# A change to a kernel

A Trainium2 kernel in raw Bass. Each change is traced through the code before it is run; then its result is given, and at the end why.

## The inputs

From the reference program:

~~~python
kernel_name = 'mk_decoder_preln_d1_seqx_r8_916a0b'
~~~

The reference program's inputs, by name, type and shape:

~~~text
x: float32 [4, 256, 256]
ctx_512: float32 [4, 256, 64]
L0_attn_W_in: float32 [4640, 256]
L0_attn_conv_w: float32 [4352, 4]
L0_attn_conv_b: float32 [4352]
L0_attn_D: float32 [32]
L0_attn_z_bias: float32 [256]
L0_attn_W_out: float32 [256, 256]
L0_xattn_W: float32 [1, 128]
L0_xattn_b: float32 [1]
L0_ffn_Wr: float32 [256, 7]
L0_ffn_br: float32 [7]
L0_ffn_gate_bias: float32 [7]
L0_ffn_Wup: float32 [7, 256, 256]
L0_ffn_bup: float32 [7, 256]
L0_ffn_Wgate: float32 [7, 256, 256]
L0_ffn_bgate: float32 [7, 256]
L0_ffn_Wdown: float32 [7, 256, 256]
L0_ffn_bdown: float32 [7, 256]
L0_ffn_Wsu: float32 [256, 256]
L0_ffn_bsu: float32 [256]
L0_ffn_Wsg: float32 [256, 256]
L0_ffn_bsg: float32 [256]
L0_ffn_Wsd: float32 [256, 256]
L0_ffn_bsd: float32 [256]
~~~

## The kernel

This version passes the check below. Parts that the changes do not touch are left out, as marked.

~~~python
from contextlib import ExitStack
import concourse.bass as bass
from concourse import mybir
P = 128
F32 = mybir.dt.float32
F32R = mybir.dt.float32r
I32 = mybir.dt.int32
BF16 = mybir.dt.bfloat16
ALU = mybir.AluOpType
ACT = mybir.ActivationFunctionType
AX = mybir.AxisListType
NSEQ, SEQ, DM = 4, 256, 256
T = NSEQ * SEQ // P
HALF = 512
KD = DM // P
NH, HD, NS = 32, 8, 64
PAIRS = NH // 2
TAPS = 4
C_X, C_B = 0, DM
C_C = C_B + NH * NS
C_Z = C_C + NH * NS
C_A = C_Z + DM
ZA = DM + NH
NE = 8
NR = 7
TOPK = 2
EPS = 1e-5
ROOT_GUESS = 0x5F3759DF
P_SEM = 0.6
NEG = -1e30
CTX = 64
BLOCK = 16
STEP0, STEPS = 32, P // BLOCK - 1
def decoder_layer(nc, x, ctx_in, W_in, conv_w, conv_b, D, z_bias, W_out, xw, xb, Wr, br, gate_bias,
# ... lines 35 to 38 left out
    cum_dram = nc.dram_tensor("cum_dram", (3, NH * T, P), BF16, kind="Internal").ap()
    with ExitStack() as stack:
        def sb(name, shape, dt=F32):
            return stack.enter_context(nc.sbuf_tensor(name, shape, dt))
        def sem(name):
            return stack.enter_context(nc.semaphore(name))
        bank = [stack.enter_context(nc.psum_tensor(f"bank{i}", [P, HALF], F32)) for i in range(8)]
        ident = sb("ident", [P, P])
# ... lines 47 to 78 left out
        conv = [sb(f"conv{i}", [P, 2, T * P]) for i in range(2)]
        taps = [sb(f"taps{i}", [P, 2, TAPS]) for i in range(2)]
        tap_b = [sb(f"tap_b{i}", [P, 2]) for i in range(2)]
        cl = [sb(f"cl{i}", [STEP0 + STEPS, 2, P], BF16) for i in range(2)]
        cr = [sb(f"cr{i}", [STEP0 + STEPS, 2, T, P], BF16) for i in range(2)]
# ... lines 84 to 132 left out
        def f32(ap):
            return ap.bitcast(F32)
        def zgate(t):
            flat = (ew_raw[1], w_raw[1])[t // 6][:].rearrange("p a d -> p (a d)")
            return flat[:, DM * (t % 6):DM * (t % 6 + 1)]
# ... lines 138 to 140 left out
        cum_in = [sem(f"cum_in{i}") for i in range(2)]
# ... lines 142 to 149 left out
        w_turned, wth_done, wtl_done = sem("w_turned"), sem("wth_done"), sem("wtl_done")
# ... lines 151 to 159 left out
        proj_done, acc_first, tap_done = sem("proj_done"), sem("acc_first"), sem("tap_done")
        expo_done, exp_done, cb_done = sem("expo_done"), sem("exp_done"), sem("cb_done")
        g_done, masked, y_done = sem("g_done"), sem("masked"), sem("y_done")
        b_turned, b_read, st_done, st_read = sem("b_turned"), sem("b_read"), sem("st_done"), sem("st_read")
# ... lines 164 to 169 left out
        yz_done, yz_turned, yz_read = sem("yz_done"), sem("yz_turned"), sem("yz_read")
# ... lines 171 to 177 left out
        eh_done, el_done, down_done, acc_done = sem("eh_done"), sem("el_done"), sem("down_done"), sem("acc_done")
        def at_least(eng, s, n):
            if not isinstance(n, int) or n > 0:
                eng.wait_ge(s, n)
        def over_pairs(eng, body):
            body(1, 0, 1)
            with eng.Fori(1, PAIRS // 2 - 1) as k:
                body(2 * k, k, 0)
                body(2 * k + 1, k, 1)
            for n in range(PAIRS - 2, PAIRS + 1):
                body(n, n // 2, n % 2)
        def last(n, ahead):
            return isinstance(n, int) and n + ahead > PAIRS
        def over_experts(eng, body):
            for e in range(2):
                body(e, e // 2, e % 2)
            with eng.Fori(1, NE // 2 - 1) as k:
                body(2 * k, k, 0)
                body(2 * k + 1, k, 1)
            for e in range(NE - 2, NE):
                body(e, e // 2, e % 2)
        block = stack.enter_context(nc.Block())
        @block.sync
        def _(sp):
            def rows(w, m):
                if isinstance(m, int) and m == 0:
                    return w[C_X:C_B].rearrange("(j r) ... -> r j ...", j=2)
                return w[C_B:C_Z].rearrange("(j r) ... -> r j ...", j=2)[bass.ds(P * (m - 1), P)]
            def load_w(m, q):
                at_least(sp, w_turned, m - 1)
                sp.dma_start(w_raw[q][:], rows(W_in, m)).then_inc(w_in[q], 16)
            def load_taps(m, q):
                at_least(sp, tap_done, 12 * (m - 1))
                sp.dma_start(taps[q][:], rows(conv_w, m)).then_inc(taps_in[q], 16)
                for j in range(2):
                    sp.dma_start(tap_b[q][:, j:j + 1], rows(conv_b.unsqueeze(1), m)[:, j, :]).then_inc(taps_in[q], 16)
            def load_cum(m, q):
                at_least(sp, expo_done, 4 * (m - 2))
                for s in range(3):
                    sp.dma_start(cl[q][T * s:T * s + T, :, :],
                                 cum_dram[s, bass.ds(2 * T * (m - 1), 2 * T), :]
                                 .rearrange("(j t) k -> t j k", j=2)).then_inc(cum_in[q], 16)
                sp.dma_start(cr[q][24:27, :, :, :].rearrange("s j t k -> s (j t k)"),
                             cum_dram[:, bass.ds(2 * T * (m - 1), 2 * T), :]
                             .rearrange("s r k -> s (r k)")).then_inc(cum_in[q], 16)
            for i in range(2):
                sp.dma_start(xres[:, 4 * i:4 * i + 4, :], x_v[:, 4 * i:4 * i + 4, :]).then_inc(x_in[i], 16)
# ... lines 225 to 252 left out
            def body(n, k, q):
                if not last(n, 1):
                    load_cum(n + 1, 1 - q)
                if not last(n, 3):
                    load_w(n + 3, 1 - q)
                if not last(n, 2):
                    load_taps(n + 2, q)
            over_pairs(sp, body)
            def load_expert(e, q):
                at_least(sp, ewl_done, 3 * (e - 1))
                for j, w in enumerate((Wup, Wgate, Wdown)):
                    sp.dma_start(ew_raw[q][:, j, :].rearrange("p (k d) -> p k d", k=KD),
                                 w[bass.ds(e, 1), :, :].rearrange("e (k p) d -> p (e k) d", p=P)).then_inc(ew_in[q], 16)
# ... lines 266 to 271 left out
            load_expert(6, 0)
            at_least(sp, ewl_done, 3 * (NE - 2))
            for j, w in enumerate((Wsu, Wsg, Wsd)):
                sp.dma_start(ew_raw[1][:, j, :].rearrange("p (k d) -> p k d", k=KD),
# ... lines 276 to 281 left out
        def _(pool):
            steps = [0]
            def link(ins):
                steps[0] += 1
                ins.then_inc(const_chain, 1)
                pool.wait_ge(const_chain, steps[0])
            link(pool.memset(ident[:], 0.0))
            pool.affine_select(out=ident[:], in_=ident[:], compare_op=ALU.not_equal, fill=1.0,
                               base=0, pattern=[[-1, P]], channel_multiplier=1).then_inc(const_done, 1)
            link(pool.memset(neg_ones[:], -1.0))
# ... lines 292 to 301 left out
            for q in (1, 0):
                link(pool.memset(cl[q][:], 1.0))
                link(pool.memset(cr[q][0:STEP0, :, :, :], 0.0))
                link(pool.memset(cr[q][STEP0:STEP0 + STEPS, :, :, :], NEG))
                link(pool.affine_select(out=cl[q][STEP0:STEP0 + STEPS, :, :], in_=cl[q][STEP0:STEP0 + STEPS, :, :],
                                        compare_op=ALU.is_ge, fill=0.0, base=-BLOCK,
                                        pattern=[[0, 2], [1, P]], channel_multiplier=-BLOCK))
                step = cr[q][STEP0:STEP0 + STEPS, :, :, :]
                link(pool.affine_select(out=step, in_=step, compare_op=ALU.is_ge, fill=0.0, base=0,
                                        pattern=[[0, 2], [0, T], [1, P]], channel_multiplier=-BLOCK))
                link(pool.affine_select(out=step, in_=step, compare_op=ALU.is_ge, fill=0.0, base=BLOCK - 1,
                                        pattern=[[0, 2], [0, T], [-1, P]], channel_multiplier=BLOCK))
                rows = cr[q][0:STEP0, :, :, :]
                for s in range(3):
                    last_one = pool.affine_select(out=rows, in_=rows, compare_op=ALU.not_equal, fill=-1.0, base=-T * s,
# ... lines 317 to 320 left out
            def prepare(m, q):
                c0 = 2 * HD * (m - 1)
                pool.tensor_copy(xp[q][:].rearrange("p t j d -> p t (j d)"), xtok[:, :, bass.ds(c0, 2 * HD)])
                pool.tensor_copy(xs[q][:], xsd[:, :, bass.ds(c0, 2 * HD)]).then_inc(xp_done, 1)
            def by_head(ap):
                return ap.rearrange("p (h d) -> p h d", h=NH)
            pool.wait_ge(x_read, 4)
            pool.wait_ge(cexp_done, 2)
            for b in range(NSEQ):
                ins = pool.tensor_tensor(by_head(xsd[:, b, :]), by_head(xtok[:, 2 * b, :]),
                                         sdec[:, b, :].unsqueeze(2).to_broadcast([P, NH, HD]), ALU.mult)
            link(ins)
            prepare(1, 1)
            pool.wait_ge(small_in, 12 * 16)
            for t in range(T):
                ins = pool.tensor_tensor(by_head(y[:, t, :]), by_head(xtok[:, t, :]),
                                         db[:].unsqueeze(2).to_broadcast([P, NH, HD]), ALU.mult)
            ins.then_inc(y_init, 1)
            pool.wait_ge(za_read, 2 * T)
            pool.tensor_tensor(z[:], z[:], zb[:].unsqueeze(1).to_broadcast([P, T, DM]), ALU.add).then_inc(z_ready, 1)
            def body(n, k, q):
                for u in range(4):
                    pool.wait_ge(g_done, 4 * (n - 1) + u + 1)
                    g_v = g[u % 2][:].rearrange("p (i k) -> p i k", k=P)
                    pool.tensor_tensor(g_v, g_v, causal[:].unsqueeze(1).to_broadcast([P, 4, P]),
                                       ALU.mult).then_inc(masked, 1)
                    if isinstance(n, int) and n == PAIRS - 1:
                        for t in (2 * u, 2 * u + 1):
                            pool.wait_ge(zgate_done, t + 1)
                            pool.tensor_tensor(z[:, t, :], z[:, t, :], zgate(t), ALU.mult).then_inc(z_gated, 1)
                    if u == 1 and not last(n, 1):
                        at_least(pool, y_done, 4 * (n - 1))
                        prepare(n + 1, 1 - q)
                if isinstance(n, int) and n == PAIRS:
                    pool.wait_ge(sig_done, T)
                    pool.tensor_scalar(sig[:], sig[:], P_SEM / 2, P_SEM / 2, ALU.mult, ALU.add).then_inc(sig_scaled, 1)
            over_pairs(pool, body)
            def expert(e, k, q):
                if isinstance(e, int) and e == 0:
                    pool.wait_ge(misc_read, 2)
                pool.tensor_copy(eb[q][:], b_cols[:, bass.ds(e, 1), :, :].rearrange("p e a k -> p (e a) k")).then_inc(eb_done, 1)
                for v in range(4):
                    pool.wait_ge(uh_done, 4 * e + v + 1)
                    pool.tensor_tensor(ul[:, v, :], u32[:, v, :], f32(uh[:, v, :]),
                                       ALU.subtract).then_inc(ul_done, 1)
                for v in range(4):
                    pool.wait_ge(eh_done, 4 * e + v + 1)
                    pool.tensor_tensor(el[:, v, :], e32[:, v, :], f32(eh[:, v, :]),
                                       ALU.subtract).then_inc(el_done, 1)
            over_experts(pool, expert)
        @block.scalar
        def _(act):
            steps = [0]
            def link(ins):
                steps[0] += 1
                ins.then_inc(act_chain, 1)
                act.wait_ge(act_chain, steps[0])
            def split_turned(i, b):
                h, k = i % 4 // 2, i % 2
                act.wait_ge(ut_turned, i + 1)
                act.copy(uth[:, k, HALF * h:HALF * (h + 1)], bank[b][:]).then_inc(uth_done, 1)
            def split_w(m, q):
                act.wait_ge(w_turned, m + 1)
                at_least(act, proj_done, 4 * (m - 1))
                act.copy(parts[:, q, :], bank[6][:]).then_inc(wth_done, 1)
            def first_tap(m, k, q, u):
                act.wait_ge(proj_done, 4 * m + u + 1)
                if u == 0:
                    act.wait_ge(taps_in[q], 48 * (k + 1))
                j, h = u // 2, u % 2
                act.activation(conv[q][:, j, HALF * h:HALF * (h + 1)], bank[u % 2][:], ACT.Identity,
                               bias=tap_b[q][:, j:j + 1], scale=taps[q][:, j, TAPS - 1:TAPS]).then_inc(acc_first, 1)
            def normalise(c, tiles, rounds):
                act.wait_ge(norm_done, rounds)
                for i, t in enumerate(tiles):
                    act.activation(xn[:, t, :], xres[:, t, :], ACT.Identity, bias=nt1[:, c + i:c + i + 1],
                                   scale=rstd[:, c + i:c + i + 1]).then_inc(xn2_done, 1)
            def evacuate_za(t):
                act.wait_ge(za_done, t + 1)
                b = bank[2 + t % 4]
                act.copy(a_log[:, t, :], b[:, DM:ZA]).then_inc(za_read, 1)
                act.copy(z[:, t, :], b[:, 0:DM]).then_inc(za_read, 1)
# ... lines 403 to 449 left out
            act.copy(woT[:].rearrange("p k d -> p (k d)"), bank[5][:]).then_inc(misc_read, 1)
            def gate_of_z(u):
                act.wait_ge(z_ready, 1)
                for t in (2 * u, 2 * u + 1):
                    act.activation(zgate(t), z[:, t, :], ACT.Tanh, scale=0.5).then_inc(ztanh_done, 1)
                for t in (2 * u, 2 * u + 1):
                    act.wait_ge(ztanh_done, t + 1)
                    act.activation(zgate(t), zgate(t), ACT.Copy, bias=0.5, scale=0.5).then_inc(zgate_done, 1)
            def pairwise(u):
                act.wait_ge(pair_read, 3)
                for t in ((1, 3), (5, 7), (0, 2), (4, 6))[u]:
                    if t == 0:
                        act.wait_ge(sig_done, 4)
                    act.activation(sig[:, t, :], sig[:, t - t % 2, :], ACT.Tanh, scale=0.5,
                                   bias=si[:, t:t + 1]).then_inc(sig_done, 1)
            def copy_yz(k, half):
                act.wait_ge(yz_turned, 2 * k + half + 1)
                act.copy(yzT[:, k, HALF * half:HALF * (half + 1)], bank[(6, 7)[half] if k else half][:]).then_inc(yz_read, 1)
            def body(n, k, q):
                for u in range(4):
                    a, b = 4 * (n - 1) + u, u % 2
                    act.wait_ge(expo_done, a + 1)
                    at_least(act, g_done, a - 1)
                    act.activation(dec[b][:], bank[4 + b][:], ACT.Exp).then_inc(exp_done, 1)
                    if not last(n, 1):
                        if u == 0:
                            at_least(act, inter_done, n - 1)
                        first_tap(n + 1, k + (q + 1) // 2, 1 - q, u)
                    if u == 0:
                        act.wait_ge(b_turned, n)
                        at_least(act, st_done, n - 1)
                        act.copy(btok[:].rearrange("p b k -> p (b k)"), bank[6][:]).then_inc(b_read, 1)
                    if u == 1:
                        act.wait_ge(st_done, n)
                        at_least(act, inter_done, n - 1)
                        s_v = bank[6][:, 0:NSEQ * 2 * HD].rearrange("p (b j d) -> p b j d", b=NSEQ, j=2)
                        for j in range(2):
                            r = slice(NS * j, NS * (j + 1))
                            act.copy(state[r, :, j, :], s_v[r, :, j, :]).then_inc(st_read, 1)
                    if u == 2 and not last(n, 2):
                        split_w(n + 2, q)
                    if isinstance(n, int) and n == PAIRS - 2:
                        gate_of_z(u)
                    if isinstance(n, int) and n == PAIRS - 1:
                        pairwise(u)
                    if isinstance(n, int) and n == PAIRS and u == 1:
                        copy_yz(0, 0)
                        copy_yz(0, 1)
            def split_expert(e, q):
                for j in range(3):
                    act.copy(ewh[q][:, j, :, :].rearrange("p k d -> p (k d)"), ew_raw[q][:, j, :]).then_inc(ewh_done, 1)
            over_pairs(act, body)
            act.wait_ge(ew_in[0], 48)
            split_expert(0, 0)
            copy_yz(1, 0)
            copy_yz(1, 1)
            normalise(T, range(4), 3)
            split_turned(4, 4)
            split_turned(5, 5)
            def copy_logits(i):
                act.wait_ge(lg_done, i + 1)
                act.copy(lgT[:, HALF * i:HALF * (i + 1)], bank[4 + i][0:NE, :]).then_inc(lgT_read, 1)
            def expert(e, k, q):
                first = isinstance(e, int) and e == 0
                act.wait_ge(eb_done, e + 1)
                for v in range(4):
                    if first and v == 2:
                        split_turned(6, 6)
                        split_turned(7, 7)
                    if first and v % 2 == 0:
                        copy_logits(v // 2)
                    act.wait_ge(up_done, 4 * e + v + 1)
                    at_least(act, e_done, 4 * (e - 1) + v + 1)
                    act.activation(u32[:, v, :], bank[v][:], ACT.Identity,
                                   bias=eb[q][:, 0, v % 2:v % 2 + 1]).then_inc(up_read, 1)
# ... lines 525 to 527 left out
                if first:
                    act.wait_ge(pexp_in, 1)
                    act.activation(lg[:], lg[:], ACT.Exp).then_inc(pexp_done, 1)
                if not (isinstance(e, int) and e == NE - 1):
                    at_least(act, down_done, 4 * e)
                    act.wait_ge(ew_in[1 - q], 48 * (k + q + 1))
                    split_expert(e + 1, 1 - q)
                def round_e(v):
                    act.wait_ge(e_done, 4 * e + v + 1)
                    at_least(act, down_done, 4 * e)
                    act.copy(eh[:, v, :], e32[:, v, :]).then_inc(eh_done, 1)
                for v in range(4):
                    act.wait_ge(gate2_done, 4 * e + v + 1)
                    at_least(act, el_done, 4 * (e - 1) + v + 1)
                    act.activation(e32[:, v, :], bank[v][:], ACT.Silu,
                                   bias=eb[q][:, 1, v % 2:v % 2 + 1]).then_inc(silu2_done, 1)
# ... lines 544 to 552 left out
        def _(dve):
            steps = [0]
            def link(ins):
                steps[0] += 1
                ins.then_inc(dve_chain, 1)
                dve.wait_ge(dve_chain, steps[0])
            def moments(first, tiles, tile):
                for i, t in enumerate(tiles):
                    ins = dve.bn_stats(stats[:, first + i, :], tile(t))
                link(ins)
                for i in range(len(tiles)):
                    ins = dve.bn_aggr(mv[:, first + i, :], stats[:, first + i, :])
                link(ins)
            def inverse_roots(s):
                link(dve.tensor_scalar(var[:, s], mv[:, s, 1], EPS, None, ALU.add))
                link(dve.tensor_scalar(bits[:, s], var[:, s].bitcast(I32), 1, None, ALU.logical_shift_right))
                link(dve.tensor_scalar(rstd[:, s].bitcast(I32), bits[:, s], -1, ROOT_GUESS, ALU.mult, ALU.add))
                for _ in range(3):
                    link(dve.scalar_tensor_tensor(out=nt0[:, s], in0=rstd[:, s], scalar=-0.5, in1=rstd[:, s],
                                                  op0=ALU.mult, op1=ALU.mult))
                    link(dve.tensor_tensor(nt0[:, s], nt0[:, s], var[:, s], ALU.mult))
                    link(dve.scalar_tensor_tensor(out=rstd[:, s], in0=nt0[:, s], scalar=1.5, in1=rstd[:, s],
                                                  op0=ALU.add, op1=ALU.mult))
                dve.scalar_tensor_tensor(out=nt1[:, s], in0=mv[:, s, 0], scalar=-1.0, in1=rstd[:, s],
                                         op0=ALU.mult, op1=ALU.mult).then_inc(norm_done, 1)
            def normalise(first, tiles):
                for i, t in enumerate(tiles):
                    c = first + i
                    dve.tensor_scalar(xn[:, t, :], xres[:, t, :], mv[:, c, 0:1], rstd[:, c:c + 1],
                                      ALU.subtract, ALU.mult).then_inc(xn_done, 1)
            def rest_turned(i, b):
                h, k = i % 4 // 2, i % 2
                s = slice(HALF * h, HALF * (h + 1))
                dve.wait_ge(uth_done, i + 1)
                dve.tensor_tensor(utl[:, k, s], bank[b][:], f32(uth[:, k, s]), ALU.subtract).then_inc(utl_done, 1)
            def rest_w(m, q):
                dve.wait_ge(wth_done, m + 1)
                dve.tensor_tensor(parts[:, 2 + q, :], bank[6][:],
                                  f32(parts[:, q, :]), ALU.subtract).then_inc(wtl_done, 1)
            def other_taps(m, q, u, ds=range(1, TAPS)):
                j, h = u // 2, u % 2
                src = bank[u % 2][:].rearrange("p (b l) -> p b l", b=2)
                dst = conv[q][:, j, HALF * h:HALF * (h + 1)].rearrange("p (b l) -> p b l", b=2)
                if ds[0] == 1:
                    dve.wait_ge(acc_first, 4 * m + u + 1)
                for d in ds:
                    if d > 1:
                        dve.wait_ge(tap_done, 3 * (4 * m + u) + d - 1)
                    dve.scalar_tensor_tensor(
                        out=dst[:, :, d:SEQ], in0=src[:, :, 0:SEQ - d], scalar=taps[q][:, j, TAPS - 1 - d:TAPS - d],
                        in1=dst[:, :, d:SEQ], op0=ALU.mult, op1=ALU.add).then_inc(tap_done, 1)
            def from_x(t):
                dve.wait_ge(x_in[t // 4], 16)
                return xres[:, t, :]
            moments(0, range(T), from_x)
            inverse_roots(slice(0, T))
            normalise(0, range(4))
            rest_w(0, 0)
# ... lines 611 to 622 left out
            dve.scalar_tensor_tensor(out=neg_abs[:], in0=a_log[:], scalar=-1.0, in1=a_log[:],
                                     op0=ALU.mult, op1=ALU.min).then_inc(nabs_done, 1)
            other_taps(0, 0, 3)
            dve.wait_ge(sp_done, 1)
# ... lines 627 to 647 left out
            def read_y(n):
                dve.wait_ge(y_done, 4 * n)
                dve.wait_ge(inter_done, n)
                dve.tensor_tensor(yint[:], bank[7][:, 2 * T * HD:2 * T * HD + NSEQ * 2 * HD].rearrange("p (b j d) -> p b j d", b=NSEQ, j=2),
                                  ecum[:, :, bass.ds(2 * (n - 1), 2)].unsqueeze(3).to_broadcast([P, NSEQ, 2, HD]),
                                  ALU.mult).then_inc(y_step, 1)
                c0 = 2 * HD * (n - 1)
# ... lines 655 to 659 left out
                dve.tensor_tensor(odd, odd, yint[:].rearrange("p b j d -> p b (j d)"), ALU.add).then_inc(y_step, 1)
            def gate_y(k, half):
                if half == 0:
                    dve.wait_ge(z_gated, T)
                s, c = slice(4 * half, 4 * half + 4), slice(P * k, P * (k + 1))
                dve.tensor_tensor(y[:, s, c], y[:, s, c], z[:, s, c], ALU.mult).then_inc(yz_done, 1)
            def split_router():
                dve.wait_ge(small_in, 12 * 16)
                dve.memset(f32(wrh[:]), 0.0)
                link(dve.memset(f32(wrl[:]), 0.0))
                link(dve.tensor_copy(wrh[:, :, 0:NR], wr_raw[:, :, 0:NR]))
                dve.tensor_tensor(wrl[:, :, 0:NR], wr_raw[:, :, 0:NR], f32(wrh[:, :, 0:NR]),
                                  ALU.subtract).then_inc(wr_done, 1)
            def body(n, k, q):
                for u in range(4):
                    a, b = 4 * (n - 1) + u, u % 2
                    dve.wait_ge(exp_done, a + 1)
                    dve.wait_ge(cb_done, a + 1)
                    at_least(dve, y_done, a - 1)
                    dve.scalar_tensor_tensor(out=g[b][:], in0=dec[b][:], scalar=1.0, in1=bank[2 + b][:],
                                             op0=ALU.min, op1=ALU.mult).then_inc(g_done, 1)
                    if u == 0:
                        if not (isinstance(n, int) and n == 1):
                            other_taps(n, q, 3, (TAPS - 1,))
                            read_y(n - 1)
                    elif not last(n, 1):
                        other_taps(n + 1, 1 - q, u - 1, (TAPS - 1,))
                    if not last(n, 1):
                        other_taps(n + 1, 1 - q, u, range(1, TAPS - 1))
                    if u == 2 and not last(n, 2):
                        rest_w(n + 2, q)
                    if isinstance(n, int) and n == PAIRS:
                        if u == 0:
                            gate_y(0, 0)
                            gate_y(0, 1)
                        if u == 1:
                            split_router()
                if isinstance(n, int) and n == 1:
                    dve.wait_ge(y_init, 1)
            def rest_expert(e, q):
                for j in range(3):
                    dve.wait_ge(ewh_done, 3 * e + j + 1)
                    dve.tensor_tensor(ewl[q][:, j, :, :].rearrange("p k d -> p (k d)"), ew_raw[q][:, j, :],
                                      f32(ewh[q][:, j, :, :].rearrange("p k d -> p (k d)")), ALU.subtract).then_inc(ewl_done, 1)
            over_pairs(dve, body)
            rest_expert(0, 0)
            read_y(PAIRS)
            dve.wait_ge(y_step, 3 * PAIRS)
            gate_y(1, 0)
            gate_y(1, 1)
            def from_projection(t):
                dve.wait_ge(o_done, t // 2 + 1)
                return bank[t // 2][:, DM * (t % 2):DM * (t % 2 + 1)]
            def from_residual(t):
                dve.wait_ge(o_read, t + 1)
                return xres[:, t, :]
            def second_block(tiles):
                s = slice(tiles[0], tiles[-1] + 1)
                dve.wait_ge(norm_done, 2 + tiles[0] // 4)
                link(dve.tensor_scalar(nt0[:, s], rstd[:, s], 1 - P_SEM, 1.0, ALU.mult, ALU.add))
                link(dve.tensor_scalar(shift[:, s], nt1[:, s], 1 - P_SEM, None, ALU.mult))
                for t in tiles:
                    dve.scalar_tensor_tensor(out=xres[:, t, :], in0=from_projection(t), scalar=nt0[:, t:t + 1],
                                             in1=sig[:, t, :], op0=ALU.mult, op1=ALU.add).then_inc(o_read, 1)
            dve.wait_ge(sig_scaled, 1)
            moments(0, range(4), from_projection)
            inverse_roots(slice(0, 4))
            second_block(range(4))
            moments(T, range(4), from_residual)
            moments(4, range(4, 8), from_projection)
            inverse_roots(slice(4, 12))
            second_block(range(4, 8))
            moments(12, range(4, 8), from_residual)
            rest_turned(4, 4)
            rest_turned(5, 5)
            inverse_roots(slice(12, 16))
            normalise(12, range(4, 8))
            rest_turned(6, 6)
# ... lines 738 to 764 left out
            def accumulate(e):
                for t in range(T):
                    dve.wait_ge(down_done, 4 * e + t // 2 + 1)
                    dve.scalar_tensor_tensor(out=xres[:, t, :], in0=bank[4 + t // 2][:, DM * (t % 2):DM * (t % 2 + 1)],
                                             scalar=prob[:, t, bass.ds(e, 1)], in1=xres[:, t, :],
                                             op0=ALU.mult, op1=ALU.add).then_inc(acc_done, 1)
            def expert(e, k, q):
                first, second, final = (isinstance(e, int) and e == i for i in (0, 1, NE - 1))
                if second:
                    for t in range(T):
# ... lines 775 to 796 left out
        def _(pe):
            def three(dst, passes, n):
                for k in range(n):
                    for i, (left, right) in enumerate(passes(k)):
                        ins = pe.matmul(dst, left, right, start=(k == 0 and i == 0), stop=(k == n - 1 and i == 2))
                return ins
            def turn_w(m, k, q, waits):
                pe.wait_ge(w_in[q], 16 * (k + 1))
                waits()
                for j in range(2):
                    for d in range(KD):
                        c = (2 * j + d) * P
                        ins = pe.transpose(bank[6][:, c:c + P], w_raw[q][:, j, d * P:(d + 1) * P], ident[:])
                ins.then_inc(w_turned, 1)
            def project_pass(m, q, u, i):
                j, h, k = u // 2, u % 2, i // 3
                if i == 0:
                    if u == 0:
                        pe.wait_ge(wtl_done, m + 1)
                    if isinstance(m, int) and m == 0 and u < 2:
                        pe.wait_ge(utl_done, 2 * u + 2)
                    at_least(pe, tap_done, 3 * (4 * m + u - 1))
                w = (wth, wth, wtl)[i % 3][q][:, j, k, :]
                x_t = (uth, utl, uth)[i % 3][:, k, HALF * h:HALF * (h + 1)]
                ins = pe.matmul(bank[u % 2][:], w, x_t, start=(i == 0), stop=(i == 3 * KD - 1))
                if i == 3 * KD - 1:
                    ins.then_inc(proj_done, 1)
            def project(m, q, u):
                for i in range(3 * KD):
                    project_pass(m, q, u, i)
            def turn_tokens(i, b):
                h, k = i % 4 // 2, i % 2
                if i < 4:
                    pe.wait_ge((xn_done, xn2_done)[h], 4)
                else:
                    pe.wait_ge((xn2_done, xn_done)[h], 8)
                for t in range(4):
                    ins = pe.transpose(bank[b][:, t * P:(t + 1) * P], xn[:, 4 * h + t, k * P:(k + 1) * P], ident[:])
                ins.then_inc(ut_turned, 1)
# ... lines 836 to 838 left out
            for k in range(KD):
                for j in range(2):
                    pe.transpose(bank[4 + k][:, j * P:(j + 1) * P], wz_rawz[:, j, k * P:(k + 1) * P], ident[:])
                pe.transpose(bank[4 + k][:, DM:ZA], wz_rawa[:, k * P:(k + 1) * P], ident[0:NH, 0:NH]).then_inc(wz_turned, 1)
            for i in range(4):
                turn_tokens(i, i)
            turn_w(1, 0, 1, lambda: pe.wait_ge(wtl_done, 1))
            def project_za(t):
                if t == 0:
                    pe.wait_ge(wzl_done, KD)
                    pe.wait_ge(utl_done, 4)
                at_least(pe, za_read, 2 * (t - 3))
                s = slice(t * P, (t + 1) * P)
                three(bank[2 + t % 4][:, 0:ZA], lambda k: [(uth[:, k, s], wzh[:, k, :]), (uth[:, k, s], wzl[:, k, :]),
                                                           (utl[:, k, s], wzh[:, k, :])], KD).then_inc(za_done, 1)
# ... lines 854 to 874 left out
            for i in range(2):
                for t in range(4):
                    ins = pe.transpose(bank[(4, 7)[i]][0:CTX, t * P:(t + 1) * P], ctx_raw[:, 4 * i + t, :], ident[:])
                ins.then_inc(ctx_turned, 1)
            def turn_x(i):
                at_least(pe, x_read, i - 1)
                for t in range(2):
                    for c in range(2):
                        col = (2 * t + c) * P
                        ins = pe.transpose(bank[2 + i % 2][:, col:col + P],
                                           conv[0][:, c, (2 * i + t) * P:(2 * i + t + 1) * P], ident[:])
                ins.then_inc(x_turned, 1)
            pe.wait_ge(tap_done, 12)
            turn_x(0)
            turn_x(1)
# ... lines 890 to 892 left out
            for c in range(2):
                ins = pe.matmul(bank[4][:, c * P:(c + 1) * P], dts[:, 16 * c:16 * c + 16, :].rearrange("p h t -> p (h t)"),
                                neg_tri[:], start=True, stop=True)
            ins.then_inc(cumT_done, 1)
            project(1, 1, 1)
            turn_x(2)
            turn_x(3)
            pe.matmul(bank[7][:, 0:T * NH], neg_tri[:], dts[:].rearrange("p h t -> p (h t)"), start=True, stop=True)
            pe.matmul(bank[7][:, T * NH:2 * T * NH], neg_ones[:], dts[:].rearrange("p h t -> p (h t)"),
                      start=True, stop=True).then_inc(cum_done, 1)
            project(1, 1, 2)
            pe.wait_ge(x_read, 4)
            pe.wait_ge(misc_read, 1)
            pe.wait_ge(wj_done, 1)
            for i in range(2):
                pe.matmul(bank[2 + i][:], wj_rep[:], ctxT[:, HALF * i:HALF * (i + 1)], start=True, stop=True).then_inc(pair_done, 1)
            for t in range(T):
                ins = pe.matmul(bank[6][:, t:t + 1], ctxT[:, t * P:(t + 1) * P], wi_wj[:, 0:1], start=True, stop=True)
            ins.then_inc(pair_done, 1)
            project(1, 1, 3)
# ... lines 913 to 915 left out
            pe.wait_ge(cum_read, 1)
            def weigh(n, q, u, i):
                a = 4 * (n - 1) + u
                j, h, b = u // 2, u % 2, u % 2
                if i == 0:
                    pe.wait_ge(masked, a + 1)
                    if u == 0:
                        pe.wait_ge(xp_done, n)
                        at_least(pe, y_step, 3 * (n - 1) - 1)
                t = 4 * h + i
                c = (2 * t + j) * HD
                ins = pe.matmul(bank[7][:, c:c + HD], g[b][:, i * P:(i + 1) * P], xp[q][:, t, j, :],
                                start=True, stop=True)
                if i == 3:
                    ins.then_inc(y_done, 1)
            def new_state(n, q, i):
                if i == 0:
                    pe.wait_ge(b_read, n)
                    pe.wait_ge(xp_done, n)
                ins = pe.matmul(bank[6][:, i * 2 * HD:(i + 1) * 2 * HD], btok[:, i, :], xs[q][:, i, :],
                                start=True, stop=True)
                if i == NSEQ - 1:
                    ins.then_inc(st_done, 1)
            def from_state(n, q, i):
                if i == 0:
                    pe.wait_ge(st_read, 2 * n)
                c = 2 * T * HD + i * 2 * HD
                ins = pe.matmul(bank[7][:, c:c + 2 * HD], conv[q][:, 1, (2 * i + 1) * P:(2 * i + 2) * P],
                                state[:, i, :, :].rearrange("p j d -> p (j d)"), start=True, stop=True)
                if i == NSEQ - 1:
                    ins.then_inc(inter_done, 1)
            def weigh_before(n, q, u, tiles):
                for i in tiles:
                    if u == 2:
                        weigh(n, q, 1, i)
                    elif not (isinstance(n, int) and n == 1):
                        weigh(n - 1, 1 - q, 3, i)
            def turn_yz(k, half):
                pe.wait_ge(yz_done, 2 * k + half + 1)
                for t in range(4):
                    ins = pe.transpose(bank[(6, 7)[half] if k else half][:, t * P:(t + 1) * P],
                                       y[:, 4 * half + t, k * P:(k + 1) * P], ident[:])
                ins.then_inc(yz_turned, 1)
            def onto_o(i, k):
                for t in (2 * i, 2 * i + 1):
                    ins = pe.matmul(bank[i][:, DM * (t % 2):DM * (t % 2 + 1)], yzT[:, k, t * P:(t + 1) * P], woT[:, k, :],
                                    start=False, stop=(k == KD - 1 and t % 2 == 1))
                return ins
            def begin_o(i):
                pe.matmul(bank[i][:], ident[:], xres[:, 2 * i:2 * i + 2, :].rearrange("p t d -> p (t d)"),
                          start=True, stop=False)
                pe.wait_ge(yz_read, 2)
                onto_o(i, 0)
            def body(n, k, q):
                for u in range(4):
                    a = 4 * (n - 1) + u
                    j, h, b = u // 2, u % 2, u % 2
                    if u == 0:
                        pe.wait_ge(cum_in[q], 64 * (k + q))
                    at_least(pe, exp_done, a - 1)
                    pe.matmul(bank[4 + b][:], cl[q][:, j, :], cr[q][:, j, 4 * h:4 * h + 4, :].rearrange("p t k -> p (t k)"),
                              start=True, stop=True).then_inc(expo_done, 1)
                    if u == 1 and not last(n, 1):
                        project_pass(n + 1, 1 - q, u, 0)
                    if u < 2:
                        pe.wait_ge(tap_done, 12 * n + (9, 12)[u])
                    at_least(pe, g_done, a - 1)
                    r = slice(NS * j, NS * (j + 1))
                    for i in range(4):
                        s = slice((4 * h + i) * P, (4 * h + i + 1) * P)
                        ins = pe.matmul(bank[2 + b][:, i * P:(i + 1) * P], conv[q][r, 0, s], conv[q][r, 1, s],
                                        start=True, stop=True)
                    ins.then_inc(cb_done, 1)
                    for i in range(3 * KD):
                        if not last(n, 1):
                            if u % 2 == 0 and i == 0:
                                weigh_before(n, q, u, (0, 1))
                            if not (u == 1 and i == 0):
                                project_pass(n + 1, 1 - q, u, i)
                            if u % 2 == 0 and i == 0:
                                weigh_before(n, q, u, (2, 3))
                        elif u % 2 == 0 and i == 0:
                            weigh_before(n, q, u, range(4))
                        if i < 4 and u % 2:
                            weigh(n, q, u - 1, i)
                            if u == 1:
                                new_state(n, q, i)
                            else:
                                from_state(n, q, i)
                    if u == 0:
                        pe.wait_ge(wtl_done, min(n + 2, PAIRS + 1) if isinstance(n, int) else n + 2)
                        for i in range(NSEQ):
                            ins = pe.transpose(bank[6][:, i * P:(i + 1) * P], conv[q][:, 0, 2 * i * P:(2 * i + 1) * P], ident[:])
                        ins.then_inc(b_turned, 1)
                    if u == 2:
                        pe.wait_ge(st_read, 2 * n)
                        if not last(n, 2):
                            turn_w(n + 2, k + 1, q, lambda: None)
                    if isinstance(n, int) and n == PAIRS:
                        if u == 0:
                            turn_yz(0, 0)
                            turn_yz(0, 1)
                        if u == 1:
                            pe.wait_ge(yz_read, 2)
                            begin_o(0)
                        if u == 2:
                            begin_o(1)
                        if u == 3:
                            begin_o(2)
            over_pairs(pe, body)
            for i in range(4):
                weigh(PAIRS, 0, 3, i)
            begin_o(3)
            turn_yz(1, 0)
            turn_yz(1, 1)
            for i in range(4):
                pe.wait_ge(yz_read, 3 + i // 2)
                onto_o(i, 1).then_inc(o_done, 1)
            turn_tokens(4, 4)
            turn_tokens(5, 5)
            def up(e, q, tiles=range(4)):
                pe.wait_ge(ewl_done, 3 * (e + 1))
                for v in tiles:
                    n, m = v // 2, v % 2
                    s = slice(HALF * n, HALF * (n + 1))
                    c = slice(P * m, P * (m + 1))
                    at_least(pe, silu2_done, 4 * (e - 1) + v + 1)
                    if isinstance(e, int) and e == 0 and m == 0:
                        pe.wait_ge(utl_done, 6 + 2 * n)
                    three(bank[v][:], lambda k: [(ewh[q][:, 0, k, c], uth[:, k, s]), (ewh[q][:, 0, k, c], utl[:, k, s]),
                                                 (ewl[q][:, 0, k, c], uth[:, k, s])], KD).then_inc(up_done, 1)
            def gate(e, q, tiles=range(4)):
                for v in tiles:
                    n, m = v // 2, v % 2
                    c = slice(P * m, P * (m + 1))
                    pe.wait_ge(up_read, 4 * e + v + 1)
                    if m == 0:
                        pe.wait_ge(ul_done, 4 * e + 2 * n + 2)
                    three(bank[v][:], lambda k: [(ewh[q][:, 1, k, c], uh[:, 2 * n + k, :]),
                                                 (ewh[q][:, 1, k, c], ul[:, 2 * n + k, :]),
                                                 (ewl[q][:, 1, k, c], uh[:, 2 * n + k, :])], KD).then_inc(gate2_done, 1)
            def down(e, q):
                for t in range(T):
# ... lines 1059 to 1061 left out
                    if t % 2 == 0:
                        if isinstance(e, int) and e == 0:
                            pe.wait_ge(bdn_read, t + 2)
                        at_least(pe, acc_done, T * (e - 1) + t + 2)
                    s = slice((t % 4) * P, (t % 4 + 1) * P)
                    ins = three(bank[4 + t // 2][:, DM * (t % 2):DM * (t % 2 + 1)],
                                lambda k: [(eh[:, 2 * n + k, s], ewh[q][:, 2, k, :]), (eh[:, 2 * n + k, s], ewl[q][:, 2, k, :]),
# ... lines 1069 to 1071 left out
            def logits(i):
                pe.wait_ge(wr_done, 1)
                pe.wait_ge(utl_done, 6 + 2 * i)
                s = slice(HALF * i, HALF * (i + 1))
                three(bank[4 + i][0:NE, :], lambda k: [(wrh[:, k, :], uth[:, k, s]), (wrh[:, k, :], utl[:, k, s]),
                                                       (wrl[:, k, :], uth[:, k, s])], KD).then_inc(lg_done, 1)
            def turn_logits():
                pe.wait_ge(lgT_read, 2)
                for t in range(T):
                    ins = pe.transpose(bank[6][:, t * 8:(t + 1) * 8], lgT[:, t * P:(t + 1) * P], ident[0:NE, 0:NE])
                ins.then_inc(gate_done, 1)
            def turn_prob():
                pe.wait_ge(prob_done, 1)
                for i in range(2):
                    for t in range(4):
                        ins = pe.transpose(bank[4 + i][0:NE, t * P:(t + 1) * P], prob[:, 4 * i + t, :], ident[:])
                    ins.then_inc(prob_turned, 1)
            def down_biases():
                pe.wait_ge(prob_read, 2)
                for i in range(4):
                    for t in range(2):
                        tt = 2 * i + t
                        ins = pe.matmul(bank[4 + i][:, DM * t:DM * (t + 1)], probT[:, tt * P:(tt + 1) * P], bd[:],
                                        start=True, stop=True)
                    ins.then_inc(bdn_done, 1)
            def expert(e, k, q):
                if isinstance(e, int) and e == 0:
                    logits(0)
                    up(0, 0, range(2))
# ... lines 1101 to 1108 left out
                    down_biases()
                else:
                    up(e, q)
                    down(e - 1, 1 - q)
# ... lines 1113 to 1115 left out
_INS = ['x', 'ctx_512', 'L0_attn_W_in', 'L0_attn_conv_w', 'L0_attn_conv_b', 'L0_attn_D', 'L0_attn_z_bias',
# ... lines 1117 to 1119 left out
_OUTS = [((NSEQ, SEQ, DM), 'float32')]
def kernel(**inputs):
# ... lines 1122 to 1127 left out
    for name in _INS:
        a = _np.ascontiguousarray(inputs[name])
        arrays[f"in_{name}_dram"] = a
        args.append(nc.dram_tensor(f"in_{name}_dram", a.shape, _mybir.dt.from_np(a.dtype), kind="ExternalInput").ap())
    for i, (shape, dtype) in enumerate(_OUTS):
        dt = _mybir.dt.from_np(_np.dtype(dtype))
        args.append(nc.dram_tensor(f"out_{i}_dram", shape, dt, kind="ExternalOutput").ap())
# ... lines 1135 to 1139 left out
~~~

## The check

Each version is built for the chip and then run in the instruction-level simulator with its race detector on. The run must end, and the outputs must be finite and agree with the reference within bounds. A version can fail by a data race, a semaphore race, a deadlock, NaN or inf, wrong values, a read of memory that it has not written, or a refusal by the build. The simulator fills memory that was never written with NaN and refuses most reads of bytes that still belong to an earlier tile.

## Change 1, to the kernel above

~~~diff
--- before.py
+++ after.py
@@ -344,8 +344,9 @@
                     g_v = g[u % 2][:].rearrange("p (i k) -> p i k", k=P)
                     pool.tensor_tensor(g_v, g_v, causal[:].unsqueeze(1).to_broadcast([P, 4, P]),
                                        ALU.mult).then_inc(masked, 1)
-                    if isinstance(n, int) and n == PAIRS - 1:
-                        for t in (2 * u, 2 * u + 1):
+                    if isinstance(n, int) and PAIRS - 2 <= n < PAIRS and 1 <= 4 * (n - PAIRS + 2) + u <= 4:
+                        v = (u - 1) % 4
+                        for t in (2 * v, 2 * v + 1):
                             pool.wait_ge(zgate_done, t + 1)
                             pool.tensor_tensor(z[:, t, :], z[:, t, :], zgate(t), ALU.mult).then_inc(z_gated, 1)
                     if u == 1 and not last(n, 1):
@@ -492,9 +493,8 @@
                         gate_of_z(u)
                     if isinstance(n, int) and n == PAIRS - 1:
                         pairwise(u)
-                    if isinstance(n, int) and n == PAIRS and u == 1:
-                        copy_yz(0, 0)
-                        copy_yz(0, 1)
+                    if isinstance(n, int) and n == PAIRS and 1 <= u <= 2:
+                        copy_yz(0, u - 1)
             def split_expert(e, q):
                 for j in range(3):
                     act.copy(ewh[q][:, j, :, :].rearrange("p k d -> p (k d)"), ew_raw[q][:, j, :]).then_inc(ewh_done, 1)
@@ -688,12 +688,10 @@
                         other_taps(n + 1, 1 - q, u, range(1, TAPS - 1))
                     if u == 2 and not last(n, 2):
                         rest_w(n + 2, q)
-                    if isinstance(n, int) and n == PAIRS:
-                        if u == 0:
-                            gate_y(0, 0)
-                            gate_y(0, 1)
-                        if u == 1:
-                            split_router()
+                    if isinstance(n, int) and n == PAIRS - 1 and u >= 2:
+                        gate_y(0, u - 2)
+                    if isinstance(n, int) and n == PAIRS and u == 1:
+                        split_router()
                 if isinstance(n, int) and n == 1:
                     dve.wait_ge(y_init, 1)
             def rest_expert(e, q):
@@ -957,45 +955,56 @@
                                        y[:, 4 * half + t, k * P:(k + 1) * P], ident[:])
                 ins.then_inc(yz_turned, 1)
             def onto_o(i, k):
+                if k == 0:
+                    pe.wait_ge(yz_read, i // 2 + 1)
                 for t in (2 * i, 2 * i + 1):
                     ins = pe.matmul(bank[i][:, DM * (t % 2):DM * (t % 2 + 1)], yzT[:, k, t * P:(t + 1) * P], woT[:, k, :],
                                     start=False, stop=(k == KD - 1 and t % 2 == 1))
                 return ins
             def begin_o(i):
+                if i < 2:
+                    pe.wait_ge(yz_read, i + 1)
                 pe.matmul(bank[i][:], ident[:], xres[:, 2 * i:2 * i + 2, :].rearrange("p t d -> p (t d)"),
                           start=True, stop=False)
-                pe.wait_ge(yz_read, 2)
-                onto_o(i, 0)
+            def exponents(n, k, q, u):
+                j, h, b = u // 2, u % 2, u % 2
+                if u == 0:
+                    pe.wait_ge(cum_in[q], 64 * (k + q))
+                at_least(pe, exp_done, 4 * (n - 1) + u - 1)
+                pe.matmul(bank[4 + b][:], cl[q][:, j, :], cr[q][:, j, 4 * h:4 * h + 4, :].rearrange("p t k -> p (t k)"),
+                          start=True, stop=True).then_inc(expo_done, 1)
+            def b_dot_c(n, q, u):
+                j, h, b = u // 2, u % 2, u % 2
+                if u < 2:
+                    pe.wait_ge(tap_done, 12 * n + (9, 12)[u])
+                at_least(pe, g_done, 4 * (n - 1) + u - 1)
+                r = slice(NS * j, NS * (j + 1))
+                for i in range(4):
+                    s = slice((4 * h + i) * P, (4 * h + i + 1) * P)
+                    ins = pe.matmul(bank[2 + b][:, i * P:(i + 1) * P], conv[q][r, 0, s], conv[q][r, 1, s],
+                                    start=True, stop=True)
+                ins.then_inc(cb_done, 1)
+            def turn_b(n, q):
+                pe.wait_ge(wtl_done, min(n + 2, PAIRS + 1) if isinstance(n, int) else n + 2)
+                for i in range(NSEQ):
+                    ins = pe.transpose(bank[6][:, i * P:(i + 1) * P], conv[q][:, 0, 2 * i * P:(2 * i + 1) * P], ident[:])
+                ins.then_inc(b_turned, 1)
             def body(n, k, q):
+                if isinstance(n, int) and n == PAIRS:
+                    last_pair(n, k, q)
+                    return
                 for u in range(4):
-                    a = 4 * (n - 1) + u
-                    j, h, b = u // 2, u % 2, u % 2
-                    if u == 0:
-                        pe.wait_ge(cum_in[q], 64 * (k + q))
-                    at_least(pe, exp_done, a - 1)
-                    pe.matmul(bank[4 + b][:], cl[q][:, j, :], cr[q][:, j, 4 * h:4 * h + 4, :].rearrange("p t k -> p (t k)"),
-                              start=True, stop=True).then_inc(expo_done, 1)
-                    if u == 1 and not last(n, 1):
+                    exponents(n, k, q, u)
+                    if u == 1:
                         project_pass(n + 1, 1 - q, u, 0)
-                    if u < 2:
-                        pe.wait_ge(tap_done, 12 * n + (9, 12)[u])
-                    at_least(pe, g_done, a - 1)
-                    r = slice(NS * j, NS * (j + 1))
-                    for i in range(4):
-                        s = slice((4 * h + i) * P, (4 * h + i + 1) * P)
-                        ins = pe.matmul(bank[2 + b][:, i * P:(i + 1) * P], conv[q][r, 0, s], conv[q][r, 1, s],
-                                        start=True, stop=True)
-                    ins.then_inc(cb_done, 1)
+                    b_dot_c(n, q, u)
                     for i in range(3 * KD):
-                        if not last(n, 1):
-                            if u % 2 == 0 and i == 0:
-                                weigh_before(n, q, u, (0, 1))
-                            if not (u == 1 and i == 0):
-                                project_pass(n + 1, 1 - q, u, i)
-                            if u % 2 == 0 and i == 0:
-                                weigh_before(n, q, u, (2, 3))
-                        elif u % 2 == 0 and i == 0:
-                            weigh_before(n, q, u, range(4))
+                        if u % 2 == 0 and i == 0:
+                            weigh_before(n, q, u, (0, 1))
+                        if not (u == 1 and i == 0):
+                            project_pass(n + 1, 1 - q, u, i)
+                        if u % 2 == 0 and i == 0:
+                            weigh_before(n, q, u, (2, 3))
                         if i < 4 and u % 2:
                             weigh(n, q, u - 1, i)
                             if u == 1:
@@ -1003,29 +1012,44 @@
                             else:
                                 from_state(n, q, i)
                     if u == 0:
-                        pe.wait_ge(wtl_done, min(n + 2, PAIRS + 1) if isinstance(n, int) else n + 2)
-                        for i in range(NSEQ):
-                            ins = pe.transpose(bank[6][:, i * P:(i + 1) * P], conv[q][:, 0, 2 * i * P:(2 * i + 1) * P], ident[:])
-                        ins.then_inc(b_turned, 1)
+                        turn_b(n, q)
                     if u == 2:
                         pe.wait_ge(st_read, 2 * n)
                         if not last(n, 2):
                             turn_w(n + 2, k + 1, q, lambda: None)
-                    if isinstance(n, int) and n == PAIRS:
-                        if u == 0:
-                            turn_yz(0, 0)
-                            turn_yz(0, 1)
-                        if u == 1:
-                            pe.wait_ge(yz_read, 2)
-                            begin_o(0)
-                        if u == 2:
-                            begin_o(1)
-                        if u == 3:
-                            begin_o(2)
+            def last_pair(n, k, q):
+                exponents(n, k, q, 0)
+                b_dot_c(n, q, 0)
+                weigh_before(n, q, 0, range(4))
+                turn_b(n, q)
+                exponents(n, k, q, 1)
+                turn_yz(0, 0)
+                b_dot_c(n, q, 1)
+                exponents(n, k, q, 2)
+                b_dot_c(n, q, 2)
+                turn_yz(0, 1)
+                begin_o(0)
+                for i in range(4):
+                    weigh(n, q, 0, i)
+                    new_state(n, q, i)
+                exponents(n, k, q, 3)
+                b_dot_c(n, q, 3)
+                begin_o(1)
+                for i in range(4):
+                    weigh(n, q, 1, i)
+                onto_o(0, 0)
+                pe.wait_ge(st_read, 2 * n)
+                for i in range(4):
+                    weigh(n, q, 2, i)
+                    from_state(n, q, i)
+                onto_o(1, 0)
+                begin_o(2)
+                for i in range(4):
+                    weigh(n, q, 3, i)
+                onto_o(2, 0)
+                begin_o(3)
+                onto_o(3, 0)
             over_pairs(pe, body)
-            for i in range(4):
-                weigh(PAIRS, 0, 3, i)
-            begin_o(3)
             turn_yz(1, 0)
             turn_yz(1, 1)
             for i in range(4):
~~~

### Trace

1. The hunks in diff order.
   - Pool `body`: the gating of `z[:, t, :]` by `zgate(t)` (`zgate_done`, `z_gated`) moves from n = 15, u = 0..3 to n = 14, u = 1..3 and n = 15, u = 0.
   - Scalar `body`: `copy_yz(0, 0)` stays at n = 16, u = 1, and `copy_yz(0, 1)` moves to u = 2 (banks 0 and 1, `yzT`, `yz_turned`, `yz_read`).
   - Vector `body`: `gate_y(0, half)` moves to n = 15, u = 2 and 3 (`z_gated`, `yz_done`, `y`). `split_router` stays at n = 16, u = 1.
   - Tensor: `onto_o` and `begin_o` get new `yz_read` waits, and `begin_o` no longer calls `onto_o`. `exponents`, `b_dot_c` and `turn_b` become functions, and `body` hands n = 16 to `last_pair`.
   - Tensor `last_pair`: a new order of banks 0 to 7 work for pair 16. The tail after `over_pairs` loses `weigh(PAIRS, 0, 3, i)` and `begin_o(3)`.

2. Loop counts. PAIRS = 16, so `over_pairs` gives n = 1 (k 0, q 1), then the device loop k = 1..6 with n = 2..13, then n = 14 (k 7, q 0), 15 (k 7, q 1) and 16 (k 8, q 0). Inside the device loop n is no int, so the `isinstance` tests skip it. `last_pair` is defined after `body` but before `over_pairs(pe, body)`, so the name resolves. `last(n, 1)` is false for n ≤ 15, so dropping those tests in `body` changes nothing there.

3. Pool gating. The value 4*(n - 14) + u is 1, 2, 3 at n = 14, u = 1..3, giving v = 0, 1, 2. It is 4 at n = 15, u = 0, giving v = (-1) % 4 = 3. All eight tiles are gated once, in order.
   Does Pool wait for something behind itself? `gate_of_z(u)` runs on the Scalar engine at the end of n = 14, step u. Pool at u = 1 needs `zgate_done` 2, from Scalar step u = 0. Pool at n = 15, u = 0 needs 8, from Scalar n = 14, u = 3. Each `masked` increment comes before the gating of its step, so the Tensor engine is not held by the current one. The `z` write follows the tanh read because `zgate_done` comes after it. This closes.

4. Vector `gate_y(0, 0)` at n = 15, u = 2 waits `z_gated` ≥ 8. Pool reaches 8 after n = 15, u = 0, which needs only `g_done` 57 and Scalar's n = 14. Columns 0..127 of `y` belong to pairs 1..8 (16 columns each), last added by `read_y(8)`, long before. So `yz_done` reaches 2 during n = 15, before `last_pair` needs it. It closes.

5. Banks 0 and 1 before the transposes of `last_pair`. `b_dot_c(16, q, 0)` waits `tap_done` 12*16 + 9 = 201. Since 3*(4*16 + 3) = 201, the taps for u = 0, 1, 2 are done and bank 0 is free. `turn_yz(0, 0)` comes after that. `b_dot_c(16, q, 1)` waits 204, so bank 1 is free before `turn_yz(0, 1)`. No bank overlap here.

6. The early part of `last_pair`, with numbers (a = 60..63).
   - `exponents` u = 0 waits `cum_in[0]` 64*8 and `exp_done` 59. `b_dot_c` u = 0 waits `g_done` 59. `weigh_before(16, q, 0, range(4))` runs `weigh(15, 1, 3, i)` and brings `y_done` to 60. `turn_b` waits `wtl_done` 17 and brings `b_turned` to 16.
   - `exponents` u = 1 waits `exp_done` 60. `turn_yz(0, 0)` brings `yz_turned` to 1. `b_dot_c` u = 1 waits `tap_done` 204, which Vector gives at n = 16, u = 0 by `other_taps(n, q, 3, (TAPS - 1,))`.
   - `exponents` u = 2 waits `exp_done` 61, from Scalar n = 16, u = 0. `b_dot_c` u = 2 waits `g_done` 61, from Vector u = 0. `turn_yz(0, 1)` brings `yz_turned` to 2.
   All of these can be met, so the Tensor engine reaches `begin_o(0)`.

7. `begin_o(0)` begins with `if i < 2: pe.wait_ge(yz_read, i + 1)`, which is `yz_read` ≥ 1. Who makes that first increment, and can it run now?
   `yz_read` is raised only by `copy_yz`, and the first call is `copy_yz(0, 0)` on Scalar at n = 16, u = 1. The call stands at the end of the step, after the block `if u == 1: act.wait_ge(st_done, n)`, the wait on `inter_done` and the two state copies. So before it comes `st_done` ≥ 16.

8. Who raises `st_done` to 16? In the printed lines only `new_state`, at `if i == NSEQ - 1: ins.then_inc(st_done, 1)`, once per pair. Pairs 1..15 bring it to 15. The sixteenth comes from `new_state(n, q, i)` in `last_pair`, in the loop directly after `begin_o(0)`:
   `turn_yz(0, 1)` / `begin_o(0)` / `for i in range(4): weigh(n, q, 0, i); new_state(n, q, i)`.
   Could an omitted line give an extra `st_done`? `new_state` is defined after the omitted Tensor setup lines, and the pair loop's printed waits, `st_done` n and `st_read` 2*n with two `st_read` per pair, fit exactly one increment per pair.

9. Could Scalar reach `copy_yz(0, 0)` another way? The Scalar `body` is printed whole, and its stream is sequential. At u = 0 it copies `btok` (`b_turned` 16, `st_done` 15) and goes on. At u = 1 it runs the exponential, then stops at `st_done` ≥ 16. The Tensor stream is held at `yz_read` ≥ 1, and the Trainium skill has that engine pulling only weight loads ahead, with matmuls in program order; the wait itself stands in its instruction stream in any case. So the cycle is: Tensor `begin_o(0)` waits for Scalar `copy_yz(0, 0)`, which waits for Tensor `new_state(16)`, which stands after `begin_o(0)`.
   In the version before, `new_state` of step u = 1 ran ahead of `pe.wait_ge(yz_read, 2)`, so the cycle was absent.

10. The remaining places, briefly. `begin_o(i)` for i ≥ 2 writes banks 2 and 3, whose g reads are ordered by `masked` for u = 2 and 3 through `weigh`. The first matmul has `start=True` over the whole bank and `onto_o` has `start=False`, so accumulation would stand. `onto_o(0, 0)` and `onto_o(1, 0)` wait `yz_read` 1, and 2 and 3 wait 2, which matches the halves of `yzT`. These lie behind the block and cannot be met first.

11. Weighing. The steps up to `begin_o(0)` show no unordered access in the moved code. The cycle of steps 7 to 9 does not depend on timing: both waits have their only producers behind each other. Forecast: the run stops in pair 16 with the Tensor engine on `yz_read` and the Scalar engine on `st_done`.

Verdict before the run: it deadlocks (chance of passing: 3 in 100).

### Result

The version deadlocked.

~~~text
DeadlockException: Deadlock detected!
simulate(): machine quiescent with 21 timeline(s) still parked — deadlock:
  core 0 I-1031: parked on SemWait { wait: SyncWait { sync_type: semaphore, id: 164, ant_name: Some("st_done"), wait_mode: sem_ge_imm, wait_value: Some(16), wait_reg: None }, receive_overhead_ns: 4 }
  core 0 I-1929: parked on SemWait { wait: SyncWait { sync_type: semaphore, id: 157, ant_name: Some("exp_done"), wait_mode: sem_ge_imm, wait_value: Some(63), wait_reg: None }, receive_overhead_ns: 11 }
  core 0 I-3434: parked on SemWait { wait: SyncWait { sync_type: semaphore, id: 179, ant_name: Some("yz_read"), wait_mode: sem_ge_imm, wait_value: Some(1), wait_reg: None }, receive_overhead_ns: 29 }
  core 0 I-4358: parked on SemWait { wait: SyncWait { sync_type: semaphore, id: 192, ant_name: Some("ewl_done"), wait_mode: sem_ge_reg, wait_value: None, wait_reg: Some("SP_tmp_257") }, receive_overhead_ns: 0 }
  core 0 I-511: parked on SemWait { wait: SyncWait { sync_type: semaphore, id: 159, ant_name: Some("g_done"), wait_mode: sem_ge_imm, wait_value: Some(63), wait_reg: None }, receive_overhead_ns: 35 }
[cut]
~~~

## Trying a fix

Steps 7 to 9 found this fault. I-3434, parked on `yz_read` 1, is the Tensor wait in `begin_o(0)`; I-1031, parked on `st_done` 16, is the Scalar wait before `copy_yz(0, 0)`. The repair must issue `new_state(16)` before that call. The list is cut.

~~~diff
--- before.py
+++ after.py
@@ -1029,8 +1029,8 @@
                 b_dot_c(n, q, 2)
                 turn_yz(0, 1)
-                begin_o(0)
                 for i in range(4):
                     weigh(n, q, 0, i)
                     new_state(n, q, i)
+                begin_o(0)
                 exponents(n, k, q, 3)
                 b_dot_c(n, q, 3)
~~~

`new_state` needs `b_read` 16, and `weigh(n, q, 0, i)` needs `masked` 61 and `y_step` 44; none depends on `yz_read`. `st_done` 16 then frees `copy_yz(0, 0)`. `begin_o(1)` needs `yz_read` 2, whose Scalar step asks only for `expo_done` 63, `g_done` 61 and `yz_turned` 2, all issued earlier. Bank 0 still starts before `onto_o(0, 0)`. The remaining risk is a hidden race from the earlier gating or in left-out lines; it looks small. Chance of passing: 90 in 100.

The patched version passed the check.

The run confirms that the moved call cures the wait cycle; the patched version was not run on a chip. The patch gives up the placement of `begin_o(0)` ahead of the `weigh` and `new_state` loop and keeps the rest of the change. The cause's "must issue `new_state(16)` before that call" is too strong: `copy_yz(0, u - 1)` could instead stand behind Scalar's exponential, ahead of `act.wait_ge(st_done, n)`.

## Why change 1 failed

The deciding rule comes from the code: each engine's waits block its own stream, so two waits whose producers stand behind each other can never both be met. In the original kernel `new_state` ran inside step u = 1 before `pe.wait_ge(yz_read, 2)`, which protected the same Scalar order. A chip would likewise hang, since these are real semaphore waits (not run there).

The trace in hindsight. The forecast was right, and steps 7 to 9 decided it. The message names both waits among the parked ones, and the patched version passed once `new_state` stood ahead of `begin_o(0)`.

The recounted values agree with the code: 201 and 204 for `tap_done`, 17 for `wtl_done`, 57 for `g_done` at Pool's move, 59 to 61 for `exp_done`.

Step 8's doubt about an extra `st_done` in omitted lines is settled: the parked wait shows that 16 was not reached. Step 4 leans on `read_y`, partly left out. No second fault showed.

To carry over. When a wait is moved earlier in one engine's stream, find the instruction that raises that semaphore, list every wait standing before it on its own engine, and check that none needs, directly or through the waits of another engine, an increment now issued after the moved wait.
